# A change to a kernel

A Trainium2 kernel in raw Bass. Each change is traced through the code before it is run; then its result is given, and at the end why.

## The kernel

This version passes the check below. Parts that the changes do not touch are left out, as marked.

~~~python
import numpy as np
from contextlib import ExitStack
import concourse.bass as bass
from concourse import mybir
def build_block(nc, t, out):
    fp32 = mybir.dt.float32
    fp32r = mybir.dt.float32r
    ALU = mybir.AluOpType
    ACT = mybir.ActivationFunctionType
    AX = mybir.AxisListType
    class Lane:
        def __init__(self, done):
            self.done, self.count, self.todo, self.waited = done, 0, [], {}
        def put(self, make, after=(), signal=True):
            self.hold(after)
            if signal:
                self.count += 1
                self.todo.append(lambda e: make(e).then_inc(self.done, 1))
            else:
                self.todo.append(make)
            return (self.done, self.count)
        def hold(self, after):
            for sem, value in after:
                if self.waited.get(sem.name, 0) < value:
                    self.waited[sem.name] = value
                    self.todo.append(lambda e, s=sem, v=value: e.wait_ge(s, v))
        def move(self, dst, src, arrival, after=()):
            self.hold(after)
            arrival.value += 16
            dst, src = (v.bitcast(fp32) if v.dtype == fp32r else v for v in (dst, src))
            self.todo.append(lambda e: e.dma_start(dst, src).then_inc(arrival.sem, 16))
            return (arrival.sem, arrival.value)
        def run(self, engine):
            for make in self.todo:
                make(engine)
    class Arrival:
        def __init__(self, sem):
            self.sem, self.value = sem, 0
    class Ring:
        def __init__(self, buffers):
            self.buffers, self.free, self.turn = buffers, [[] for _ in buffers], 0
        def take(self):
            i = self.turn % len(self.buffers)
            self.turn += 1
            return i, self.buffers[i], self.free[i]
    B, L, D = t["x"].shape
    P = 128
    H, HD = 16, 32
    MLP = t["W1"].shape[1]
    KD = D // P
    KM = MLP // P
    CH = 512
    NCH = L // CH
    TT = CH // P
    NG = H * HD // P
    GH = P // HD
    KT = L // P
    LN_EPS, RMS_EPS, Q_EPS = 1e-5, 1e-6, 1e-5
    SCALE = float(HD) ** -0.5
    ROUND = 12582912.0
    whole = ExitStack()
    with whole:
        def sem(name):
            return whole.enter_context(nc.semaphore(name))
        def sb_in(ctx):
            return lambda name, shape, dt=fp32: ctx.enter_context(nc.sbuf_tensor(name, shape, dt))
# ... lines 67 to 71 left out
        def arrival(name):
            arrivals.append(Arrival(sem(name)))
            return arrivals[-1]
        def everything():
            return ([(l.done, l.count) for l in lanes if l.count]
                    + [(a.sem, a.value) for a in arrivals if a.value])
        qk_dram = nc.dram_tensor("qk_parts", (B, 2, 2 * D, L), fp32, kind="Internal").ap()
        v_dram = nc.dram_tensor("v_rows", (B, L, D), fp32, kind="Internal").ap()
        x1_dram = nc.dram_tensor("x_after_attention", (B, L, D), fp32, kind="Internal").ap()
        rows_dram = nc.dram_tensor("cond_rows", (6, B, D), fp32, kind="Internal").ap()
        GATE1, GATE1_BIAS, GATE2, GATE2_BIAS, RMS_SCALE, RMS_SHIFT = range(6)
        psum = whole.enter_context(nc.psum_tensor("psum", [P, 8, 512], fp32))
        bank_free = [[] for _ in range(8)]
        ident = keep("ident", [P, P])
        ones = keep("ones", [P, HD])
# ... lines 87 to 93 left out
        t_ones = pool.put(lambda e: e.memset(ones[:, :], 1.0))
        def three_pass(dst, terms, after, signal_last=True):
            parts = []
            for lh, ll, rh, rl in terms:
                parts += [(lh, rh), (lh, rl), (ll, rh)]
            token = None
            for n, (a, b) in enumerate(parts):
                last = n == len(parts) - 1
                token = pe.put(lambda e, a=a, b=b, n=n, last=last: e.matmul(
                    dst, a, b, start=(n == 0), stop=last),
                    after=after if n == 0 else (), signal=last and signal_last)
            return token
        def split_weights(raw, hi, lo, after):
            t_hi = act.put(lambda e: e.activation(hi, raw, ACT.Copy), after=after)
            t_lo = dve.put(lambda e: e.tensor_tensor(lo, raw, hi.bitcast(fp32), ALU.subtract),
                           after=list(after) + [t_hi])
            return [t_hi, t_lo]
        s1 = ExitStack()
        sb = sb_in(s1)
# ... lines 113 to 148 left out
        BT, G, BE, BQK, B1 = 0, (24, 32), (28, 36), 40, 48
# ... lines 150 to 175 left out
        for half in range(2):
# ... lines 177 to 186 left out
            def col(at, n=KD):
                return cols[:, at:at + n].unsqueeze(2).to_broadcast([P, n, B])
# ... lines 189 to 206 left out
        for half, (gate, with_bias, bias) in enumerate(((0, 1, 2), (2, 3, 3))):
# ... lines 208 to 224 left out
        WR = t["w_proj"].shape[0] // P
# ... lines 226 to 236 left out
        def quantise():
# ... lines 238 to 313 left out
            for n in range(2):
                for k in range(KD):
                    t_mm = pe.put(lambda e, n=n, k=k: e.matmul(
                        psum[0:B, bank, :], cqT[:, k, :], wpT[:, k, n * D:(n + 1) * D],
                        start=(k == 0), stop=(k == KD - 1)),
                        after=[t_cqT, t_wT] + bank_free[bank], signal=(k == KD - 1))
                t_e = dve.put(lambda e, n=n: e.tensor_tensor(
                    emb[:, n, :], psum[0:B, bank, :], out_bias[:, n, :], ALU.add),
                    after=[t_mm, t_ob])
                bank_free[bank] = [t_e]
                t_emb.append(t_e)
            t_e = dve.put(lambda e: e.scalar_tensor_tensor(
                emb[:, 0, :], emb[:, 0, :], 1.0, out_bias[:, 2, :], ALU.add, ALU.mult),
                after=[t_emb[0]])
            sp.move(rows_dram[4:6, :, :].rearrange("n b d -> b n d"), emb[:, :, :], a_rows,
                    after=[t_e, t_emb[1]])
            yield
        quant = quantise()
        def normalise(x_tile, xn_tile, st, mo, inv, t_in, after, eps=LN_EPS):
# ... lines 333 to 335 left out
            for i in range(TT):
                t_s2 = dve.put(lambda e, i=i: e.bn_aggr(mo[:, i, :], st[:, i, :]), after=[t_s])
            t_v = dve.put(lambda e: e.tensor_scalar(inv[:, :], mo[:, :, 1], eps, None, ALU.add),
                          after=[t_s2])
            t_v = dve.put(lambda e: e.reciprocal(inv[:, :], inv[:, :]), after=[t_v])
            t_q = act.put(lambda e: e.activation(inv[:, :], inv[:, :], ACT.Sqrt), after=[t_v])
            return [dve.put(lambda e, i=i: e.tensor_scalar(
                xn_tile[:, i, :], x_tile[:, i, :], mo[:, i, 0:1], inv[:, i:i + 1],
                ALU.subtract, ALU.mult), after=[t_q] + after) for i in range(TT)]
        n_chunks = B * NCH
        mm_banks = Ring([3, 4, 5, 6, 7])
        tr_banks = Ring([0, 1])
# ... lines 348 to 352 left out
        for c in range(n_chunks):
            b, half = divmod(c, NCH)
            if c + 1 < n_chunks:
                nxt = (c + 1) % 2
                t_x[c + 1] = sp.move(x_bufs[nxt][:, :, :], x_chunk[c + 1], a_x[nxt],
                                     after=x_read[nxt])
            _, (hi, lo), hT_free = hT.take()
            t_h = []
            xn_read = []
            for f in range(KD):
                i_tr, bank, free = tr_banks.take()
                for i in range(TT):
                    t_tr = pe.put(lambda e, i=i, f=f, bank=bank: e.transpose(
                        psum[:, bank, i * P:(i + 1) * P], xn[:, i, f * P:(f + 1) * P],
                        ident[:, :]), after=t_xn + free + s0_done, signal=(i == TT - 1))
                xn_read.append(t_tr)
                t_f = dve.put(lambda e, f=f, bank=bank, b=b: e.tensor_scalar(
                    h_full[:, f, :], psum[:, bank, :], ln_scale[:, 0, f, b:b + 1],
                    ln_shift[:, 0, f, b:b + 1], ALU.mult, ALU.add),
                    after=[t_tr] + t_ln1 + h_read)
                tr_banks.free[i_tr] = [t_f]
                t_hi = act.put(lambda e, f=f, hi=hi: e.activation(
                    hi[:, f, :], h_full[:, f, :], ACT.Copy), after=[t_f] + hT_free)
                t_lo = dve.put(lambda e, f=f, hi=hi, lo=lo: e.tensor_tensor(
                    lo[:, f, :], h_full[:, f, :], hi[:, f, :].bitcast(fp32), ALU.subtract),
                    after=[t_hi] + hT_free)
                t_h.append([t_hi, t_lo])
            h_read = [t_hi, t_lo]
            hT_last = []
            for j in range(2 * KD):
                i_mm, bank, free = mm_banks.take()
                t_mm = three_pass(psum[:, bank, :], [
                    (wqkv_hi[:, k, j * P:(j + 1) * P], wqkv_lo[:, k, j * P:(j + 1) * P],
                     hi[:, k, :], lo[:, k, :]) for k in range(KD)],
                    after=free + [x for k in t_h for x in k] + [x for k in t_wqkv for x in k])
                i_o, o, o_free = qk_out.take()
                bias = cols[:, BQK + j:BQK + j + 1]
                t_a = act.put(lambda e, o=o, bank=bank, bias=bias: e.activation(
                    o[:, 0, :], psum[:, bank, :], ACT.Identity, bias=bias),
                    after=[t_mm, t_cols] + o_free)
                t_b = dve.put(lambda e, o=o, bank=bank, bias=bias: e.scalar_tensor_tensor(
                    o[:, 1, :], psum[:, bank, :], bias, o[:, 0, :].bitcast(fp32),
                    ALU.add, ALU.subtract), after=[t_a] + o_free)
                mm_banks.free[i_mm] = [t_b]
                t_st = sp.move(qk_dram[b, :, j * P:(j + 1) * P, half * CH:(half + 1) * CH]
                               .rearrange("s p t -> p s t"), o[:, :, :], a_qk[i_o],
                               after=[t_a, t_b])
                qk_out.free[i_o] = [t_st]
                if j == 1 and c + 1 < n_chunks:
                    nxt = (c + 1) % 2
                    t_xn = normalise(x_bufs[nxt], xn, stats, moments, inv_std, [t_x[c + 1]],
                                     xn_read)
                    x_read[nxt] = t_xn
                if c >= 1 and j >= 2:
                    next(quant, None)
            for i in range(TT):
                i_mm, bank, free = mm_banks.take()
                t_mm = three_pass(psum[:, bank, :], [
                    (hi[:, k, i * P:(i + 1) * P], lo[:, k, i * P:(i + 1) * P],
                     wqkv_hi[:, k, 2 * D:3 * D], wqkv_lo[:, k, 2 * D:3 * D]) for k in range(KD)],
                    after=free)
                i_o, o, o_free = v_out.take()
                t_v = dve.put(lambda e, o=o, bank=bank: e.tensor_tensor(
                    o[:, :], psum[:, bank, :], bv[:, :], ALU.add), after=[t_mm, t_bv] + o_free)
                mm_banks.free[i_mm] = [t_v]
                at = half * CH + i * P
                t_st = sp.move(v_dram[b, at:at + P, :], o[:, :], a_v[i_o], after=[t_v])
                v_out.free[i_o] = [t_st]
            hT.free[0] = [t_mm]
        for _ in quant:
            pass
        s1_done = everything()
        sq.close()
        s1.close()
        for lane in lanes:
            lane.hold(s1_done)
        s2 = ExitStack()
        sb = sb_in(s2)
        PARTS = 3 * HD
        ROWS = PARTS + 2
        k_stack = [sb(f"k_stack{i}", [ROWS, GH, L], fp32r) for i in range(2)]
        q_stack = [sb(f"q_stack{i}", [ROWS, GH, CH], fp32r) for i in range(3)]
        v_group = [sb(f"v_group{i}", [P, KT, P]) for i in range(2)]
        probs = [sb(f"probs{i}", [P, GH, 2, CH]) for i in range(2)]
        prob_sum = sb("prob_sum", [P, GH, CH])
        attn = [sb(f"attn{i}", [P, NG, L]) for i in range(2)]
        wproj_hi = sb("wproj_hi", [P, KD, D], fp32r)
        wproj_lo = sb("wproj_lo", [P, KD, D], fp32r)
        attn_hi = sb("attn_hi", [P, NG, P], fp32r)
        attn_lo = sb("attn_lo", [P, NG, P], fp32r)
        x_res = [sb(f"x_res{i}", [P, D]) for i in range(2)]
        x_gated = sb("x_gated", [P, D])
        x1_out = [sb(f"x1_out{i}", [P, D]) for i in range(2)]
        gates = [sb(f"gates{i}", [P, 2, D]) for i in range(2)]
        den_inv = sb("den_inv", [P, CH])
        max_part = sb("max_part", [P, GH * TT * NCH])
        max_q = sb("max_q", [P, GH * TT])
        negmax_hi = sb("negmax_hi", [GH * TT, P], fp32r)
        negmax_lo = sb("negmax_lo", [GH * TT, P], fp32r)
        a_k = [arrival(f"a_k{i}") for i in range(2)]
        a_q = [arrival(f"a_q{i}") for i in range(3)]
        a_m = [arrival(f"a_m{i}") for i in range(3)]
        a_vg = [arrival(f"a_vg{i}") for i in range(2)]
        a_xr = [arrival(f"a_xr{i}") for i in range(2)]
        a_x1 = [arrival(f"a_x1{i}") for i in range(2)]
        a_g = [arrival(f"a_g{i}") for i in range(2)]
        a_wp2 = arrival("a_wproj")
        SMAX, ST, PV_BANK, DEN_BANK = (0, 1), (2, 4), 6, 7
        t_ones_rows = [dve.put(lambda e, k=k: e.memset(
            k[PARTS:ROWS, :, :].bitcast(fp32), 1.0)) for k in k_stack]
        units = [(b, g, h) for b in range(B) for g in range(NG) for h in range(NCH)]
        NU = len(units)
        PER_B = NG * NCH
        k_free, q_free, vg_free = [[], []], [[], [], []], [[], []]
        t_k, t_q, t_vg, t_m, t_g = {}, {}, {}, {}, {}
        def load_group(G):
            b, g = divmod(G, NG)
            at = D + g * P
            for n, part in enumerate((0, 1, 0)):
                t_k[G] = sp.move(
                    k_stack[G % 2][n * HD:(n + 1) * HD, :, :],
                    qk_dram[b, part, at:at + P, :].rearrange("(h d) t -> d h t", h=GH),
                    a_k[G % 2], after=k_free[G % 2])
            t_vg[G] = sp.move(
                v_group[G % 2][:, :, :],
                v_dram[b, :, g * P:(g + 1) * P].rearrange("(k p) f -> p k f", p=P),
                a_vg[G % 2], after=vg_free[G % 2])
        def load_q(u):
            b, g, h = units[u]
            for n, part in enumerate((0, 0, 1)):
                t_q[u] = sp.move(
                    q_stack[u % 3][n * HD:(n + 1) * HD, :, :],
                    qk_dram[b, part, g * P:(g + 1) * P, h * CH:(h + 1) * CH]
                    .rearrange("(h d) t -> d h t", h=GH),
                    a_q[u % 3], after=q_free[u % 3])
        gates_read = [[], []]
        def load_gates(b):
            for n, kind in enumerate((GATE1, GATE1_BIAS)):
                t_g[b] = sp.move(gates[b % 2][:, n, :], rows_dram[kind, b].partition_broadcast(P),
                                 a_g[b % 2], after=gates_read[b % 2])
        smax_banks = Ring(list(SMAX))
        st_banks = Ring(list(ST))
        def smax_tile(u, n):
            b, g, _ = units[u]
            G = b * NG + g
            h, rest = divmod(n, TT * NCH)
            i, kh = divmod(rest, NCH)
            i_b, bank, free = smax_banks.take()
            q, k = q_stack[u % 3], k_stack[G % 2]
            t_mm = pe.put(lambda e: e.matmul(
                psum[:, bank, :], q[0:PARTS, h, i * P:(i + 1) * P],
                k[0:PARTS, h, kh * CH:(kh + 1) * CH], start=True, stop=True),
                after=free + [t_k[G], t_q[u]])
            t_r = dve.put(lambda e: e.reduce_max(max_part[:, n:n + 1], psum[:, bank, :], AX.X),
                          after=[t_mm] + max_part_read)
            smax_banks.free[i_b] = [t_r]
            return t_r
        max_part_read, negmax_read = [], []
        def send_max(u, t_last):
            t_c = dve.put(lambda e: e.tensor_reduce(
                max_q[:, :], max_part[:, :].rearrange("p (n k) -> p n k", k=NCH), axis=AX.X,
                op=ALU.max), after=[t_last])
            max_part_read[:] = [t_c]
            i_b, bank, free = smax_banks.take()
            t_tr = pe.put(lambda e: e.transpose(psum[0:GH * TT, bank, 0:P], max_q[:, :],
                                                ident[:, :]), after=free + [t_c])
            t_hi = dve.put(lambda e: e.tensor_scalar(
                negmax_hi[:, :], psum[0:GH * TT, bank, 0:P], -1.0, None, ALU.mult),
                after=[t_tr] + negmax_read)
            t_lo = dve.put(lambda e: e.scalar_tensor_tensor(
                negmax_lo[:, :], psum[0:GH * TT, bank, 0:P], -1.0,
                negmax_hi[:, :].bitcast(fp32), ALU.mult, ALU.subtract), after=[t_hi])
            smax_banks.free[i_b] = [t_lo]
            for n, m in enumerate((negmax_hi, negmax_lo)):
                row = q_stack[u % 3][PARTS + n:PARTS + n + 1, :, :]
                t_m[u] = sp.move(row, m[:, :], a_m[u % 3],
                                 after=[t_hi, t_lo] + q_free[u % 3])
            negmax_read[:] = [t_m[u]]
        probs_read = [[], []]
        prob_sum_read, attn_hi_read = [], []
        attn_read = [[], []]
        attn_done = {}
        pv_free, den_free = [], []
        x_gated_read = []
        x1_read = [[], []]
        xr_read = [[], []]
        t_xr = {}
        t_wproj = []
        def load_x_res(n):
            b, i = divmod(n, KT)
            t_xr[n] = sp.move(x_res[n % 2][:, :], t["x"][b, i * P:(i + 1) * P, :], a_xr[n % 2],
                              after=xr_read[n % 2])
        def project(n):
            b, i = divmod(n, KT)
            src = attn[b % 2]
            cut = slice(i * P, (i + 1) * P)
            t_hi = act.put(lambda e: e.activation(attn_hi[:, :, :], src[:, :, cut], ACT.Copy),
                           after=attn_done[b] + attn_hi_read)
            t_lo = dve.put(lambda e: e.tensor_tensor(
                attn_lo[:, :, :], src[:, :, cut], attn_hi[:, :, :].bitcast(fp32), ALU.subtract),
                after=[t_hi] + attn_hi_read)
            if i == KT - 1:
                attn_read[b % 2] = [t_hi, t_lo]
            t_xg = pool.put(lambda e: e.tensor_tensor(
                x_gated[:, :], x_res[n % 2][:, :], gates[b % 2][:, 1, :], ALU.add),
                after=[t_xr[n], t_g[b]] + x_gated_read)
            xr_read[n % 2] = [t_xg]
            def products():
                i_b, bank, free = smax_banks.take()
                t_mm = three_pass(psum[:, bank, :], [
                    (attn_hi[:, k, :], attn_lo[:, k, :], wproj_hi[:, k, :], wproj_lo[:, k, :])
                    for k in range(KD)], after=free + [t_hi, t_lo] + t_wproj)
                attn_hi_read[:] = [t_mm]
                o = x1_out[n % 2]
                t_y = dve.put(lambda e: e.tensor_tensor(
                    o[:, :], psum[:, bank, :], gates[b % 2][:, 0, :], ALU.mult),
                    after=[t_mm, t_g[b]] + x1_read[n % 2])
                smax_banks.free[i_b] = [t_y]
                t_x1 = dve.put(lambda e: e.tensor_tensor(
                    o[:, :], o[:, :], x_gated[:, :], ALU.add), after=[t_y, t_xg])
                x_gated_read[:] = [t_x1]
                if i == KT - 1:
                    gates_read[b % 2] = [t_x1]
                x1_read[n % 2] = [sp.move(x1_dram[b, i * P:(i + 1) * P, :], o[:, :], a_x1[n % 2],
                                          after=[t_x1])]
            return products
        def value_products(u, s, j, start):
            b, g, _ = units[u]
            G = b * NG + g
            kt = 2 * s + j
            pb = probs[s % 2]
            for h in range(GH):
                t_pv = pe.put(lambda e, h=h: e.matmul(
                    psum[h * HD:(h + 1) * HD, PV_BANK, :],
                    v_group[G % 2][:, kt, h * HD:(h + 1) * HD], pb[:, h, j, :],
                    start=(kt == 0), stop=(kt == KT - 1)),
                    after=(t_p[s] + [t_vg[G]] + pv_free) if h == 0 else (),
                    signal=(h == GH - 1))
            return t_pv
        load_group(0)
        load_q(0)
        if NU > 1:
            load_q(1)
        load_gates(0)
        raw_view = t["Wproj"].rearrange("(k p) n -> p k n", p=P)
        t_raw = sp.move(prob_sum[:, :, :], raw_view, a_wp2)
        t_wproj += split_weights(prob_sum[:, :, :], wproj_hi[:, :, :], wproj_lo[:, :, :],
                                 [t_raw])
        prob_sum_read[:] = t_wproj
        pe.hold(t_ones_rows)
        N_MAX = GH * TT * NCH
        for n in range(N_MAX):
            t_r = smax_tile(0, n)
        send_max(0, t_r)
        SUMMED = 3
        deferred = []
        def later():
            if deferred:
                deferred.pop(0)()
        for u, (b, g, half) in enumerate(units):
            G = b * NG + g
            if half == 0 and (G + 1) * NCH < NU:
                load_group(G + 1)
            if u + 2 < NU:
                load_q(u + 2)
            if u % PER_B == 0 and b >= 1:
                load_gates(b)
            if b >= 1:
                load_x_res(u - PER_B)
            t_p = {}
            max_at = 0
            for s in range(KT // 2):
                pb = probs[s % 2]
                t_p[s] = []
                if b >= 1 and s == 1:
                    products = project(u - PER_B)
                for h in range(GH):
                    i_b, bank, free = st_banks.take()
                    q, k = q_stack[u % 3], k_stack[G % 2]
                    for j in range(2):
                        kt = 2 * s + j
                        t_mm = pe.put(lambda e, h=h, kt=kt, j=j, bank=bank, q=q, k=k: e.matmul(
                            psum[:, bank + j, :], k[0:ROWS, h, kt * P:(kt + 1) * P],
                            q[0:ROWS, h, :], start=True, stop=True),
                            after=free + [t_m[u], t_q[u], t_k[G]], signal=(j == 1))
                    t_e = act.put(lambda e, h=h, bank=bank, pb=pb: e.activation(
                        pb[:, h, :, :], psum[:, bank:bank + 2, :], ACT.Exp, scale=SCALE),
                        after=[t_mm] + probs_read[s % 2])
                    st_banks.free[i_b] = [t_e]
                    t_p[s].append(t_e)
                    if u + 1 < NU:
                        for _ in range(N_MAX // (KT // 2 * GH)):
                            t_r = smax_tile(u + 1, max_at)
                            max_at += 1
                            later()
                    else:
                        later()
                    if s > 0 and h % 2 == 1:
                        t_pv = value_products(u, s - 1, h // 2, False)
                    if b >= 1 and s == 2 and h == 0:
                        products()
                if s > 0:
                    probs_read[(s - 1) % 2] = [t_pv] + probs_read_pool
                if s == KT // 2 - 1:
                    q_free[u % 3] = [t_mm]
                    if half == NCH - 1:
                        k_free[G % 2] = [t_mm]
                probs_read_pool = []
                if s < SUMMED:
                    if s == 0:
                        t_sum = pool.put(lambda e, pb=pb: e.tensor_tensor(
                            prob_sum[:, :, :], pb[:, :, 0, :], pb[:, :, 1, :], ALU.add),
                            after=t_p[s] + prob_sum_read)
                    else:
                        for j in range(2):
                            t_sum = pool.put(lambda e, pb=pb, j=j: e.tensor_tensor(
                                prob_sum[:, :, :], prob_sum[:, :, :], pb[:, :, j, :], ALU.add),
                                after=t_p[s] + [t_sum])
                    probs_read_pool = [t_sum]
            if u + 1 < NU:
                send_max(u + 1, t_r)
            s = KT // 2 - 1
            for j in range(2):
                t_pv = value_products(u, s, j, False)
            if half == NCH - 1:
                vg_free[G % 2] = [t_pv]
            terms = [probs[s % 2][:, :, j, :] for s in range(SUMMED, KT // 2) for j in range(2)]
            terms.append(prob_sum[:, :, :])
            for n, term in enumerate(terms):
                for h in range(GH):
                    t_den = pe.put(lambda e, n=n, h=h, term=term: e.matmul(
                        psum[h * HD:(h + 1) * HD, DEN_BANK, :], ones[:, :], term[:, h, :],
                        start=(n == 0), stop=(n == len(terms) - 1)),
                        after=[t_sum, t_ones] + den_free, signal=(h == GH - 1))
            probs_read[s % 2] = [t_den]
            probs_read[(s - 1) % 2] = probs_read[(s - 1) % 2] + [t_den]
            prob_sum_read[:] = [t_den]
            def normal(u=u, b=b, g=g, half=half, t_pv=t_pv, t_den=t_den):
                tokens = []
                def piece(n):
                    cut = slice(n * P, (n + 1) * P)
                    tokens.append(dve.put(lambda e: e.reciprocal(
                        den_inv[:, cut], psum[:, DEN_BANK, cut]), after=[t_den]))
                    if n == TT - 1:
                        t_n = dve.put(lambda e: e.tensor_tensor(
                            attn[b % 2][:, g, half * CH:(half + 1) * CH], psum[:, PV_BANK, :],
                            den_inv[:, :], ALU.mult), after=tokens + [t_pv] + attn_read[b % 2])
                        pv_free[:] = [t_n]
                        den_free[:] = [t_n]
                        attn_done[b] = [t_n]
                return [lambda n=n: piece(n) for n in range(TT)]
            deferred += normal()
        while deferred:
            later()
        for n in range((B - 1) * KT, B * KT):
            load_x_res(n)
            project(n)()
        s2_done = everything()
        s2.close()
        for lane in lanes:
            lane.hold(s2_done)
        s3 = ExitStack()
        sb = sb_in(s3)
        w1_hi = sb("w1_hi", [P, KD, MLP], fp32r)
        w1_lo = sb("w1_lo", [P, KD, MLP], fp32r)
        w2_hi = sb("w2_hi", [P, KM, D], fp32r)
        w2_lo = sb("w2_lo", [P, KM, D], fp32r)
        sw = ExitStack()
        PIECE = 4 * 512
        w_raw = Ring([sb_in(sw)(f"w_raw{i}", [P, PIECE]) for i in range(4)])
        a_wr = [arrival(f"a_wr{i}") for i in range(4)]
        t_w1, t_w2 = [], []
        for n in range(KM // 4):
            for which in (1, 2):
                i_r, raw, free = w_raw.take()
                if which == 1:
                    src = t["W1"].rearrange("(k p) m -> p k m", p=P)[:, :, n * 512:(n + 1) * 512]
                    cut = (slice(None), slice(None), slice(n * 512, (n + 1) * 512))
                    hi, lo = w1_hi, w1_lo
                else:
                    src = t["W2"].rearrange("(k p) m -> p k m", p=P)[:, 4 * n:4 * n + 4, :]
                    cut = (slice(None), slice(4 * n, 4 * n + 4), slice(None))
                    hi, lo = w2_hi, w2_lo
                view = raw[:, :].rearrange("p (k m) -> p k m", k=4)
                t_r = sp.move(view, src, a_wr[i_r], after=free)
                t_s = split_weights(view, hi[cut], lo[cut], [t_r])
                w_raw.free[i_r] = t_s
                (t_w1 if which == 1 else t_w2).append(t_s)
        sw_done = everything()
        sw.close()
        for lane in lanes:
            lane.hold(sw_done)
        x1 = [sb(f"x1_{i}", [P, TT, D]) for i in range(2)]
        xn_mlp = sb("xn2", [P, TT, D])
        h_hi = sb("h2_hi", [P, KD, CH], fp32r)
        h_lo = sb("h2_lo", [P, KD, CH], fp32r)
        work = Ring([sb(f"work{i}", [P, CH]) for i in range(4)])
        g_parts = Ring([sb(f"g_parts{i}", [P, 2, CH], fp32r) for i in range(3)])
        rows3 = sb("rows3", [P, 4, D])
        y_out = Ring([sb(f"y_out{i}", [P, D]) for i in range(2)])
# ... lines 753 to 759 left out
        ACC = (0, 1, 2, 3)
# ... lines 761 to 767 left out
        def load_x1(c):
            b, half = divmod(c, NCH)
            t_x1[c] = sp.move(x1[c % 2][:, :, :],
                              x1_dram[b, half * CH:(half + 1) * CH, :]
                              .rearrange("(t p) d -> p t d", p=P), a_x1r[c % 2],
                              after=x1_free[c % 2])
        def load_rows3(b):
            for n in range(4):
                t_rows3[b] = sp.move(rows3[:, n, :],
                                     rows_dram[GATE2 + n, b].partition_broadcast(P), a_r3,
                                     after=rows3_free)
        def add_bias(c):
            b = c // NCH
            return pool.put(lambda e: e.tensor_tensor(
                x1[c % 2][:, :, :], x1[c % 2][:, :, :],
                rows3[:, 1, :].unsqueeze(1).to_broadcast([P, TT, D]), ALU.add),
                after=[t_rows3[b]] + t_norm[c])
        t_norm, t_biased = {}, {}
        lag = []
        def up(c, i):
            i_b, bank, free = up_banks.take()
            t_mm = three_pass(psum[:, bank, :], [
                (w1_hi[:, k, i * P:(i + 1) * P], w1_lo[:, k, i * P:(i + 1) * P],
                 h_hi[:, k, :], h_lo[:, k, :]) for k in range(KD)],
                after=free + t_h + t_w1[i // 4])
            if i == KM - 1:
                h_free[:] = [t_mm]
            i_w, w, w_free = work.take()
            i_g, gp, g_free = g_parts.take()
            bias = cols[:, B1 + i:B1 + i + 1]
            t_f = act.put(lambda e: e.activation(w[:, :], psum[:, bank, :], ACT.Gelu, bias=bias),
                          after=[t_mm] + w_free)
            t_hi = act.put(lambda e: e.activation(gp[:, 0, :], psum[:, bank, :], ACT.Gelu,
                                                  bias=bias), after=g_free)
            up_banks.free[i_b] = [t_hi]
            t_lo = dve.put(lambda e: e.tensor_tensor(
                gp[:, 1, :], w[:, :], gp[:, 0, :].bitcast(fp32), ALU.subtract),
                after=[t_f, t_hi] + g_free)
            work.free[i_w] = [t_lo]
            def down():
                for n in range(TT):
                    cut = slice(n * P, (n + 1) * P)
                    pairs = ((0, w2_hi), (0, w2_lo), (1, w2_hi))
                    for m, (part, w2) in enumerate(pairs):
                        last = i == KM - 1 and m == 2
                        t_d = pe.put(lambda e, n=n, cut=cut, part=part, w2=w2, m=m, last=last:
                                     e.matmul(psum[:, ACC[n], :], gp[:, part, cut],
                                              w2[:, i, :], start=(i == 0 and m == 0),
                                              stop=last),
                                     after=([t_hi, t_lo] + t_w2[i // 4]
                                            + (acc_free[n] if i == 0 else [])) if m == 0 else (),
                                     signal=m == 2)
                    t_down[n] = t_d
                g_parts.free[i_g] = [t_d]
            return down
        t_down = [None] * TT
        def finish_first(c):
            b = c // NCH
            t_x2 = []
            for n in range(TT):
                i_w, w, w_free = work.take()
                t_y = dve.put(lambda e, n=n, w=w: e.tensor_tensor(
                    w[:, :], psum[:, ACC[n], :], rows3[:, 0, :], ALU.mult),
                    after=[t_down[n], t_rows3[b]] + w_free)
                acc_free[n] = [t_y]
                t_x2.append(dve.put(lambda e, n=n, w=w: e.tensor_tensor(
                    x1[c % 2][:, n, :], x1[c % 2][:, n, :], w[:, :], ALU.add),
                    after=[t_y, t_biased[c]]))
                work.free[i_w] = [t_x2[-1]]
            return t_x2
        def finish_second(c, t_x2):
            for n in range(TT):
                i_w, w, w_free = work.take()
                t_s = act.put(lambda e, n=n, w=w: e.activation(
                    w[:, :], x1[c % 2][:, n, :], ACT.Square,
                    accum_out=square_sum[:, n:n + 1]), after=[t_x2[n]] + w_free + square_read)
                work.free[i_w] = [t_s]
            t_r = dve.put(lambda e: e.tensor_scalar(
                square_sum[:, :], square_sum[:, :], 1.0 / D, RMS_EPS, ALU.mult, ALU.add),
                after=[t_s])
            t_r = dve.put(lambda e: e.reciprocal(square_sum[:, :], square_sum[:, :]),
                          after=[t_r])
            return act.put(lambda e: e.activation(square_sum[:, :], square_sum[:, :], ACT.Sqrt),
                           after=[t_r])
        def finish_third(c, t_r, n):
            b, half = divmod(c, NCH)
            i_y, y, y_free = y_out.take()
# ... lines 855 to 925 left out
        for s_, v_ in final:
            sp.todo.append(lambda e, s_=s_, v_=v_: e.wait_ge(s_, v_))
        @block.sync
        def _(engine):
            sp.run(engine)
        @block.scalar
        def _(engine):
            act.run(engine)
        @block.vector
        def _(engine):
            dve.run(engine)
        @block.gpsimd
        def _(engine):
            pool.run(engine)
        @block.tensor
        def _(engine):
            pe.run(engine)
_SHORT = {"cond_1024": "cond"}
def kernel(**inputs):
# ... lines 945 to 948 left out
    for name, a in inputs.items():
# ... lines 950 to 952 left out
        tensors[short] = nc.dram_tensor(f"in_{short}", a.shape, mybir.dt.from_np(a.dtype),
                                        kind="ExternalInput").ap()
    x = arrays["in_x"]
    out = nc.dram_tensor("out_0", x.shape, mybir.dt.from_np(x.dtype), kind="ExternalOutput").ap()
# ... lines 957 to 960 left out
~~~

## The check

Each version is built for the chip and then run in the instruction-level simulator with its race detector on. The run must end, and the outputs must be finite and agree with the reference within bounds. A version can fail by a data race, a semaphore race, a deadlock, NaN or inf, wrong values, a read of memory that it has not written, or a refusal by the build. The simulator fills memory that was never written with NaN and refuses most reads of bytes that still belong to an earlier tile.

## Change 1, to the kernel above

~~~diff
--- before.py
+++ after.py
@@ -445,6 +445,7 @@
         x1_out = [sb(f"x1_out{i}", [P, D]) for i in range(2)]
         gates = [sb(f"gates{i}", [P, 2, D]) for i in range(2)]
         den_inv = sb("den_inv", [P, CH])
+        weighted = [sb(f"weighted{i}", [P, CH]) for i in range(2)]
         max_part = sb("max_part", [P, GH * TT * NCH])
         max_q = sb("max_q", [P, GH * TT])
         negmax_hi = sb("negmax_hi", [GH * TT, P], fp32r)
@@ -457,7 +458,7 @@
         a_x1 = [arrival(f"a_x1{i}") for i in range(2)]
         a_g = [arrival(f"a_g{i}") for i in range(2)]
         a_wp2 = arrival("a_wproj")
-        SMAX, ST, PV_BANK, DEN_BANK = (0, 1), (2, 4), 6, 7
+        SMAX, ST, PV_BANK, DEN_BANK = (0, 1, 2), (3, 4, 5), 6, 7
         t_ones_rows = [dve.put(lambda e, k=k: e.memset(
             k[PARTS:ROWS, :, :].bitcast(fp32), 1.0)) for k in k_stack]
         units = [(b, g, h) for b in range(B) for g in range(NG) for h in range(NCH)]
@@ -576,7 +577,7 @@
                 x1_read[n % 2] = [sp.move(x1_dram[b, i * P:(i + 1) * P, :], o[:, :], a_x1[n % 2],
                                           after=[t_x1])]
             return products
-        def value_products(u, s, j, start):
+        def value_products(u, s, j):
             b, g, _ = units[u]
             G = b * NG + g
             kt = 2 * s + j
@@ -604,109 +605,126 @@
         for n in range(N_MAX):
             t_r = smax_tile(0, n)
         send_max(0, t_r)
-        SUMMED = 3
-        deferred = []
-        def later():
-            if deferred:
-                deferred.pop(0)()
+        SUMMED = KT // 2 - 1
+        LAST = KT // 2 - 1
+        PROJ_LAG = PER_B + 1
+        t_weighted, t_den = {}, {}
+        weighted_read = [[], []]
+        def sum_probs(s, t_p):
+            pb = probs[s % 2]
+            if s == 0:
+                t_sum = pool.put(lambda e: e.tensor_tensor(
+                    prob_sum[:, :, :], pb[:, :, 0, :], pb[:, :, 1, :], ALU.add),
+                    after=t_p + prob_sum_read)
+            else:
+                for j in range(2):
+                    t_sum = pool.put(lambda e, j=j: e.tensor_tensor(
+                        prob_sum[:, :, :], prob_sum[:, :, :], pb[:, :, j, :], ALU.add),
+                        after=t_p + t_summed)
+            t_summed[:] = [t_sum]
+        t_summed = []
+        def denominators(u, n, last):
+            term = prob_sum[:, :, :] if last else probs[LAST % 2][:, :, n, :]
+            for h in range(GH):
+                t = pe.put(lambda e, h=h: e.matmul(
+                    psum[h * HD:(h + 1) * HD, DEN_BANK, :], ones[:, :], term[:, h, :],
+                    start=(n == 0), stop=last),
+                    after=(t_summed if last else ()) or [t_ones] + den_free,
+                    signal=(h == GH - 1))
+            t_den[u] = t
+            if last:
+                prob_sum_read[:] = [t]
+            else:
+                probs_read[LAST % 2] = probs_read[LAST % 2] + [t]
+        def normalise_attention(u):
+            b, g, half = units[u]
+            t_i = dve.put(lambda e: e.reciprocal(den_inv[:, :], psum[:, DEN_BANK, :]),
+                          after=[t_den[u]])
+            den_free[:] = [t_i]
+            t_n = dve.put(lambda e: e.tensor_tensor(
+                attn[b % 2][:, g, half * CH:(half + 1) * CH], weighted[u % 2][:, :],
+                den_inv[:, :], ALU.mult), after=[t_i, t_weighted[u]] + attn_read[b % 2])
+            weighted_read[u % 2] = [t_n]
+            attn_done[b] = [t_n]
         for u, (b, g, half) in enumerate(units):
             G = b * NG + g
             if half == 0 and (G + 1) * NCH < NU:
                 load_group(G + 1)
             if u + 2 < NU:
                 load_q(u + 2)
-            if u % PER_B == 0 and b >= 1:
+            if u % PER_B == 1 and b >= 1:
                 load_gates(b)
-            if b >= 1:
-                load_x_res(u - PER_B)
+            tile = u - PROJ_LAG
+            if tile >= 0:
+                load_x_res(tile)
             t_p = {}
-            max_at = 0
+            max_tokens = []
             for s in range(KT // 2):
                 pb = probs[s % 2]
                 t_p[s] = []
-                if b >= 1 and s == 1:
-                    products = project(u - PER_B)
-                for h in range(GH):
-                    i_b, bank, free = st_banks.take()
+                if tile >= 0 and s == LAST:
+                    products = project(tile)
+                def scores(h, s=s, pb=pb):
                     q, k = q_stack[u % 3], k_stack[G % 2]
                     for j in range(2):
                         kt = 2 * s + j
-                        t_mm = pe.put(lambda e, h=h, kt=kt, j=j, bank=bank, q=q, k=k: e.matmul(
-                            psum[:, bank + j, :], k[0:ROWS, h, kt * P:(kt + 1) * P],
+                        i_b, bank, free = st_banks.take()
+                        t_mm = pe.put(lambda e, bank=bank, kt=kt: e.matmul(
+                            psum[:, bank, :], k[0:ROWS, h, kt * P:(kt + 1) * P],
                             q[0:ROWS, h, :], start=True, stop=True),
-                            after=free + [t_m[u], t_q[u], t_k[G]], signal=(j == 1))
-                    t_e = act.put(lambda e, h=h, bank=bank, pb=pb: e.activation(
-                        pb[:, h, :, :], psum[:, bank:bank + 2, :], ACT.Exp, scale=SCALE),
-                        after=[t_mm] + probs_read[s % 2])
-                    st_banks.free[i_b] = [t_e]
+                            after=free + [t_m[u], t_q[u], t_k[G]])
+                        t_e = act.put(lambda e, bank=bank, j=j: e.activation(
+                            pb[:, h, j, :], psum[:, bank, :], ACT.Exp, scale=SCALE),
+                            after=[t_mm] + probs_read[s % 2])
+                        st_banks.free[i_b] = [t_e]
                     t_p[s].append(t_e)
+                    return t_mm
+                def maxima():
                     if u + 1 < NU:
-                        for _ in range(N_MAX // (KT // 2 * GH)):
-                            t_r = smax_tile(u + 1, max_at)
-                            max_at += 1
-                            later()
-                    else:
-                        later()
-                    if s > 0 and h % 2 == 1:
-                        t_pv = value_products(u, s - 1, h // 2, False)
-                    if b >= 1 and s == 2 and h == 0:
-                        products()
+                        max_tokens.append(smax_tile(u + 1, len(max_tokens)))
+                for pair in range(GH // 2):
+                    maxima()
+                    t_mm = scores(2 * pair)
+                    maxima()
+                    if s > 0:
+                        t_pv = value_products(u, s - 1, pair)
+                    elif u > 0 and pair == 0:
+                        denominators(u - 1, 0, False)
+                        denominators(u - 1, 1, False)
+                    elif u > 0:
+                        denominators(u - 1, 2, True)
+                    maxima()
+                    t_mm = scores(2 * pair + 1)
+                    maxima()
                 if s > 0:
-                    probs_read[(s - 1) % 2] = [t_pv] + probs_read_pool
-                if s == KT // 2 - 1:
-                    q_free[u % 3] = [t_mm]
-                    if half == NCH - 1:
-                        k_free[G % 2] = [t_mm]
-                probs_read_pool = []
+                    probs_read[(s - 1) % 2] = [t_pv] + (t_summed if s - 1 < SUMMED else [])
                 if s < SUMMED:
-                    if s == 0:
-                        t_sum = pool.put(lambda e, pb=pb: e.tensor_tensor(
-                            prob_sum[:, :, :], pb[:, :, 0, :], pb[:, :, 1, :], ALU.add),
-                            after=t_p[s] + prob_sum_read)
-                    else:
-                        for j in range(2):
-                            t_sum = pool.put(lambda e, pb=pb, j=j: e.tensor_tensor(
-                                prob_sum[:, :, :], prob_sum[:, :, :], pb[:, :, j, :], ALU.add),
-                                after=t_p[s] + [t_sum])
-                    probs_read_pool = [t_sum]
+                    sum_probs(s, t_p[s])
+            q_free[u % 3] = [t_mm]
+            if half == NCH - 1:
+                k_free[G % 2] = [t_mm]
             if u + 1 < NU:
-                send_max(u + 1, t_r)
-            s = KT // 2 - 1
+                send_max(u + 1, max_tokens[-1])
             for j in range(2):
-                t_pv = value_products(u, s, j, False)
+                t_pv = value_products(u, LAST, j)
+            probs_read[LAST % 2] = [t_pv]
             if half == NCH - 1:
                 vg_free[G % 2] = [t_pv]
-            terms = [probs[s % 2][:, :, j, :] for s in range(SUMMED, KT // 2) for j in range(2)]
-            terms.append(prob_sum[:, :, :])
-            for n, term in enumerate(terms):
-                for h in range(GH):
-                    t_den = pe.put(lambda e, n=n, h=h, term=term: e.matmul(
-                        psum[h * HD:(h + 1) * HD, DEN_BANK, :], ones[:, :], term[:, h, :],
-                        start=(n == 0), stop=(n == len(terms) - 1)),
-                        after=[t_sum, t_ones] + den_free, signal=(h == GH - 1))
-            probs_read[s % 2] = [t_den]
-            probs_read[(s - 1) % 2] = probs_read[(s - 1) % 2] + [t_den]
-            prob_sum_read[:] = [t_den]
-            def normal(u=u, b=b, g=g, half=half, t_pv=t_pv, t_den=t_den):
-                tokens = []
-                def piece(n):
-                    cut = slice(n * P, (n + 1) * P)
-                    tokens.append(dve.put(lambda e: e.reciprocal(
-                        den_inv[:, cut], psum[:, DEN_BANK, cut]), after=[t_den]))
-                    if n == TT - 1:
-                        t_n = dve.put(lambda e: e.tensor_tensor(
-                            attn[b % 2][:, g, half * CH:(half + 1) * CH], psum[:, PV_BANK, :],
-                            den_inv[:, :], ALU.mult), after=tokens + [t_pv] + attn_read[b % 2])
-                        pv_free[:] = [t_n]
-                        den_free[:] = [t_n]
-                        attn_done[b] = [t_n]
-                return [lambda n=n: piece(n) for n in range(TT)]
-            deferred += normal()
-        while deferred:
-            later()
-        for n in range((B - 1) * KT, B * KT):
-            load_x_res(n)
-            project(n)()
+            t_weighted[u] = act.put(lambda e, u=u: e.activation(
+                weighted[u % 2][:, :], psum[:, PV_BANK, :], ACT.Copy),
+                after=[t_pv] + weighted_read[u % 2])
+            pv_free[:] = [t_weighted[u]]
+            if u > 0:
+                normalise_attention(u - 1)
+            if tile >= 0:
+                products()
+        denominators(NU - 1, 0, False)
+        denominators(NU - 1, 1, False)
+        denominators(NU - 1, 2, True)
+        normalise_attention(NU - 1)
+        for tile in range(max(NU - PROJ_LAG, 0), B * KT):
+            load_x_res(tile)
+            project(tile)()
         s2_done = everything()
         s2.close()
         for lane in lanes:
~~~

### Trace

1. The diff, hunk by hunk.
   - `weighted` is added: two [128, 512] fp32 SBUF tiles.
   - Banks change to `SMAX=(0,1,2)` and `ST=(3,4,5)`, single banks; 6 and 7 keep their roles.
   - `value_products` loses `start`.
   - `later`/`deferred`/`normal` go. `sum_probs`, `denominators` and `normalise_attention` arrive, with `SUMMED = LAST = KT//2-1` and `PROJ_LAG = PER_B+1`.
   - The unit loop is rebuilt: one score bank per exp, denominators of unit u-1 inside s=0 of unit u, an ACT copy of bank 6 into `weighted`, and normalisation and projection one unit later.
   - The tail loop is rewritten.

2. Sizes. Bank-wide products with D columns fit D=512; `NG = H * HD // P` gives NG=4. With L=1024 (the old `SUMMED = 3` and `s == 2` fit it), KT=8, NCH=2, PER_B=8 and LAST=3. Do the maxima add up? Four `maxima()` calls per pair, two pairs and four s give 32. `N_MAX` = 4·4·2 = 32. In general 8·KT/2 = 16·NCH on both sides, so `max_tokens[-1]` is the last tile.

3. Space. `weighted` adds 4096 bytes per partition. The printed s2 tiles sum, old part first: 32768+24576+8192+32768+8192+32768+16384+4096+4096+2048+4096+8192+2048+1216 = 181440; with `weighted`, 185536. The hidden `keep` tiles prevent a full total, but there is more than 5 KiB before the roughly 208 KiB that the Trainium skill's SBUF page gives as usable. If MLP=2048, the untouched s3 tiles need about 200 KiB beside the same kept tiles, more than s2.

4. Late binding, since the lambdas run at `run`. In `scores`, `q`, `k`, `h` and `pb` belong to one call, and `bank`, `kt`, `j` are defaults. In `denominators`, `term`, `n` and `last` belong to one call and `h=h` is bound; the local `t` shadows the input dict only inside that function. `normalise_attention` unpacks its own `b, g, half`. The copy binds `u=u`. No stale index is found.

5. Score banks. Each `scores` call takes two ring slots: h=0 gets 3,4; h=1 gets 5,3. The second use of 3 waits for `st_banks.free[i_b] = [t_e]`, the exp that read it. `t_p[s]` keeps only the j=1 token, but it is a cumulative ACT count, and reaching it includes the j=0 increment.

6. `probs`, unit u.
   - s=0 writes probs[0] after `probs_read[0]`, set at s=3 of u-1 to the PV of s=2 plus `t_summed`. At that moment `t_summed` is the s=2 sum, because `sum_probs(s)` follows that line.
   - Can s=1 overwrite probs[1] before the postponed denominators read it? `probs_read[LAST % 2] = probs_read[LAST % 2] + [t]` runs in s=0, before the s=1 scores are queued, so the exps wait for it.
   - s=2 waits for PV and sum of s=0; s=3 for those of s=1.
   - The denominator matmuls n=0,1 name no `t_p`, but PE already waited on `t_p[LAST]` in `value_products(u, LAST, 0)`. That read is ordered.

7. The odd expression `(t_summed if last else ()) or [t_ones] + den_free`. With last=False it gives `[t_ones] + den_free`; with last=True it gives `t_summed`, never empty by then. The n=2 products sit behind n=0 on the same lane, whose waits have already been met. `start` is at n=0 and `stop` at n=2, for each 32-partition quadrant: two terms of the last s plus `prob_sum`, covering s=0..2. The sum is complete.

8. `prob_sum`. Pool's s=0 write waits on `prob_sum_read`. In unit u the last denominator call is in pair 1 of s=0, before `sum_probs(0, ...)`, so the token is that of u-1. Unit 0 uses `t_wproj`. Does PE in turn need that new sum? It waits for the old s=2 sum only, so there is no cycle.

9. Bank 6. The copy waits on `t_pv`; the next unit's first PV, at s=1, carries `pv_free` = that copy. The copy also waits on `weighted_read[u % 2]`, the normalisation of u-2, queued at the end of u-1. The final multiply names `t_weighted[u]`. ACT reading PSUM into SBUF fp32 is legal.

10. Bank 7 and `den_inv`. `den_free` is now only the reciprocal `t_i`, formerly `t_n`. Bank 7 itself is safe. But `reciprocal` of u overwrites `den_inv`, which `t_n` of u-1 reads, and its only token, `t_den[u]`, leads back to `t_i`. Is that an unordered write after read on DVE? `t_n(u-1)` is queued at the end of iteration u. In iteration u+1 `send_max` queues `t_c` with `after=[t_last]`, a DVE wait on a later DVE count, which covers `t_n(u-1)`, before `reciprocal` of u. The last iteration has no `send_max`; there `products()` follows `normalise_attention(NU-2)` and its `t_x1` waits on `t_y`, again a later DVE count, before the final reciprocal. With B≥2, tile = NU-10 ≥ 0, so that path exists. With B=1 it would not, leaving DVE's strict FIFO and the pipeline flush between its instructions. B is not printed; the double-buffered batch tiles suit B≥2.

11. Projection lag. Tile 0 is projected in iteration 9. Unit 7, the last of batch 0, is normalised at the end of iteration 8, so `attn_done[0]` is final. Tile 7 runs in iteration 16 and sets `attn_read[0]`; the first batch-2 write, unit 16, is queued at the end of 17 and waits for it. Tile 8 at u=17 finds `attn_done[1]` from unit 15, queued at the end of 16. In-loop tiles are 0..NU-10 and the tail does NU-9..NU-1, with B·KT = NU. None is lost or repeated.

12. Gates and x. `load_gates(2)` at u=17 waits `gates_read[0]`, set by tile 7's `products()` at the end of 16; the load moved by exactly the lag. `load_gates(1)` at u=9 precedes tile 8. `load_x_res` waits for the Pool add of tile-2, already queued, and that add waited for the arrival, so increments on each `a_xr` do not overlap.

13. Deadlock search. SP at the start of u=17 waits on DVE at the end of 16, which needs maxima, projection and loads that SP issued earlier. PE denominators in s=0 of u wait for `t_i(u-2)`, queued on DVE at the end of u-1. DVE's projection subtraction at s=3 waits for ACT's copy, which sits after the s=2 exps; of DVE, those need only work queued before it. PE `products()` waits on that subtraction and on a ring bank whose reader is earlier. All waits point backwards in trace order, so no cycle forms.

14. q and k. `q_free` and `k_free` now come after the s loop, with the last score matmul of the unit. `load_q(u+2)` uses slot (u-1)%3, freed in u-1. The trailing `maxima()` read unit u+1's tiles, whose slots are not those freed, except k when both units share a group, where `k_free` is not set.

15. Weighing. No new tile is read before it is written and each bank has one owner chain. The riskiest access is the `den_inv` overwrite after the weakened `den_free`; `t_c ... after=[t_last]`, and `t_x1` at the end, close it for B≥2. The arithmetic is the same sum, product and reciprocal, so values should agree. The forecast is a pass, with the residual risk in that `den_inv` ordering and in unseen sizes.

Verdict before the run: it passes the check (chance of passing: 86 in 100).

### Result

The version failed with a data race.

~~~text
RaceCondition: Single-core race (core 0)
READ(prob_sum) without proper synchronization with prior op WRITE(prob_sum) which is Pool instruction #11, but this READ is only synchronized with Pool instructions through #10.
Prior Instruction I-17078 :  PL TensorTensor wait:S[pool_done]>=5 out=[dt.float32@prob_sum_set:[[2048, 128], [1, 2048]]] in=[dt.float32@prob_sum_set:[[2048, 128], [1, 2048]], dt.float32@probs1_set:[[4096, 128], [1024, 4], [1, 512]]] op=AluOpType.add  update:S[pool_done]++1
Current Instruction I-17079 :  PL TensorTensor out=[dt.float32@prob_sum_set:[[2048, 128], [1, 2048]]] in=[dt.float32@prob_sum_set:[[2048, 128], [1, 2048]], dt.float32@probs1_set+512:[[4096, 128], [1024, 4], [1, 512]]] op=AluOpType.add  update:S[pool_done]++1
~~~

## Trying a fix

The message says that Pool's I-17079 reads `prob_sum`, written by I-17078, Pool instruction #11, while being synchronised only through #10. The operands show which pair: I-17078 adds `probs1` at `j=0`, I-17079 at offset 512, that is `j=1`, so this is `sum_probs` at an odd `s`. There both adds use `after=t_p + t_summed`, and `t_summed[:] = [t_sum]` runs only after the loop. The first add therefore waits for the previous sum, `pool_done>=5`, and for the second `hold` emits nothing, those counts being met. The replaced code had `after=t_p[s] + [t_sum]`, which advanced with each `j`; the new `after` set the fault off. At `s=2` the pair has the same slip. The repair must publish each add's token before the next is queued; doing so inside the loop covers both pairs.

~~~diff
--- before.py
+++ after.py
@@ -622,4 +622,5 @@
                         prob_sum[:, :, :], prob_sum[:, :, :], pb[:, :, j, :], ALU.add),
                         after=t_p + t_summed)
+                    t_summed[:] = [t_sum]
             t_summed[:] = [t_sum]
         t_summed = []
~~~

Each accumulating add now waits for the one before it, at `s=1` and `s=2` alike. The final `t_summed` is still the `j=1` token, so `denominators` and `probs_read` receive the same counts, and no memory is added. The wait points to an add already queued on Pool, so it closes no cycle. What remains is a second fault hidden by the early stop, chiefly `den_inv` or the unprinted sizes; the recount finds those accesses ordered when `B` is at least 2. Chance of passing: 88 in 100.

The patched version passed the check.

The run confirms that the renewed token removes the reported race and that no second fault shows under the check; the patched version was not run on a chip. The patch cures the fault: each `j=1` add now waits for its `j=0` add, as in the kernel before, and only their possible overlap is given up. No part of the change is lost. For `B=1`, no printed wait orders the last two `den_inv` overwrites, and `B` is not printed.

## Why change 1 failed

By the message, a Pool read needs a wait or an explicit drain behind an earlier Pool write of the same bytes.

Chip harm is unclear (not run). Both adds cover 128 partitions of the same tiles, so each core rereads what it wrote itself, whereas the Trainium skill's GPSIMD page warns of partitions written by a different core.

The trace in hindsight. Step 8 is incomplete. It treated `prob_sum` but checked only the s=0 write against `prob_sum_read`, and PE's reads; the else branch was never walked for j=0 then j=1. Step 7's "The sum is complete" counted the terms without their order. Step 15 then called the `den_inv` overwrite the riskiest access, while the race lay in the `prob_sum` adds.

The printed diff showed it: running s=1 by hand gives both adds the same token.

Step 10 is incomplete too. It offered strict FIFO and the pipeline flush as the remaining order for B=1. The Trainium skill's VectorE page warns that the flush does not make a same-engine read after write safe; that warning concerns the opposite order to this write after read, so the order was left unproven. For B≥2 it also named no wait between `t_n` of NU-3 and the reciprocal of NU-2; `t_x1` in `products()` of the iteration NU-2 covers it. The patched version keeps these `den_inv` lines.

To carry over. When a chained accumulation moves into a helper, check that the token each add waits on is renewed inside the loop and not only after it. Walk every pair of instructions on one engine in which the later reads what the earlier wrote, adjacent or not, and find the wait that orders them.
